# A change to a kernel

A Trainium2 kernel in raw Bass. Each change is traced through the code before it is run; then its result is given, and at the end why.

## The inputs

The reference program's inputs, by name, type and shape:

~~~text
L0_attn_a_x: float32 [8, 512, 256]
L0_attn_a_Wq: float32 [256, 256]
L0_attn_a_bq: float32 [256]
L0_attn_a_Wk: float32 [256, 256]
L0_attn_a_bk: float32 [256]
L0_attn_a_Wv: float32 [256, 256]
L0_attn_a_bv: float32 [256]
L0_attn_a_Wo: float32 [256, 256]
L0_attn_a_bo: float32 [256]
L0_attn_b_scale1: float32 [256]
L0_attn_b_scale2: float32 [256]
L0_attn_b_wq: float32 [256, 256]
L0_attn_b_wk: float32 [256, 256]
L0_attn_b_wv: float32 [256, 256]
L0_attn_b_wg1: float32 [16, 256]
L0_attn_b_bg1: float32 [16]
L0_attn_b_wg2: float32 [256, 16]
L0_attn_b_bg2: float32 [256]
L0_attn_b_wog: float32 [256, 256]
L0_attn_b_bog: float32 [256]
L0_attn_b_wo: float32 [256, 256]
L0_attn_b_w_gate: float32 [1024, 256]
L0_attn_b_w_up: float32 [1024, 256]
L0_attn_b_w_down: float32 [256, 1024]
L0_ffn_router_w: float32 [16, 256]
L0_ffn_router_b: float32 [16]
L0_ffn_w1: float32 [1024, 256]
L0_ffn_b1: float32 [1024]
L0_ffn_w2: float32 [256, 1024]
L0_ffn_b2: float32 [256]
~~~

## The kernel

This version passes the check below. Parts that the changes do not touch are left out, as marked.

~~~python
from contextlib import ExitStack
import concourse.bass as bass
from concourse import mybir
ALU = mybir.AluOpType
ACT = mybir.ActivationFunctionType
AX_X = mybir.AxisListType.X
F32 = mybir.dt.float32
F32R = mybir.dt.float32r
BF16 = mybir.dt.bfloat16
P = 128
B, L, D = 8, 512, 256
H, DH = 16, 16
NC = D // P
NT = L // P
HU = P // DH
NPAIR = HU // 2
NMS = NPAIR * NT
HG = 4
OR = DH + 1
KEEP = max(1, min(L, int(0.6 * L)))
DROP = L - KEEP
# ... lines 22 to 26 left out
QS = 0.25
PASSES = ((0, 0), (0, 1), (1, 0))
VZ_STRIDE = 1160
PT_BUFS = 4
DVE_LINKS = 18
DVE_LINKS_B = 50
# ... lines 33 to 39 stand in the diff
def tasks_of(b_last, g):
    if not b_last:
        return TASKS[g]
    return [t for t in TASKS[g] if t in (("V", "O0", "mx", "O1") if g == 0 else ("O0", "O1"))]
def per_batch(kinds):
    return sum(t in kinds for g in (0, 1) for t in TASKS[g])
def constant_wait(eng, const):
    eng.wait_ge(const["ready"], const["count"])
class Link:
    def __init__(self, eng, sem, const):
        self.eng, self.sem, self.const, self.base, self.n = eng, sem, const, 0, 0
    def __call__(self, ins, alone=False):
        ins.then_inc(self.sem, 1)
        self.n += 1
        self.eng.wait_ge(self.sem, self.base + self.n)
# ... lines 55 to 57 left out
    def enter(self, i, per):
        self.start, self.per = self.n + self.base, per
        self.base, self.n = self.start + per * i, 0
    def leave(self, times):
        assert self.n == self.per, (self.n, self.per)
# ... lines 63 to 68 stand in the diff
    xT_lo = sb("xT_lo", [P, NC, L], F32R)
    xT_parts = (xT_hi, xT_lo)
    q_st = [sb(f"q_st{i}", [P, NPAIR, L], F32R) for i in range(2)]
# ... lines 72 to 77 stand in the diff
    mx = sb("mx", [P, NT, HU], F32)
    ksum = sb("ksum", [P, 2], F32)
    kmean = sb("kmean", [P, HU], F32)
    kmean_w = [sb(f"kmean_w{i}", [P, P], F32R) for i in range(2)]
    mean_sb = [sb(f"mean{i}", [HU, L], F32) for i in range(2)]
    m_hi = sb("m_hi", [HU, L], F32R)
    m_lo = sb("m_lo", [HU, L], F32R)
    sp_u = sb("sp_u", [HU, L], F32)
    spars = sb("spars", [P, L], F32)
    race = sb("race", [P, PADS + L], F32)
# ... lines 88 to 94 stand in the diff
    ve = sb("ve", [P, NT], F32)
    rstd = sb("rstd", [P, NT], F32)
    stage = [oa[:, NC * n:NC * (n + 1), :] for n in range(3)]
    w_q = [sb(f"wq_a{i}", [P, NC, D], F32R) for i in range(2)]
    w_k = [sb(f"wk_a{i}", [P, NC, D], F32R) for i in range(2)]
    w_o = [sb(f"wo_a{i}", [P, NC, D], F32R) for i in range(2)]
    w_v = sb("wv_a", [P, NC, D], F32)
# ... lines 102 to 104 left out
    bv_all = sb("bv_all", [P, D], F32)
    bo_all = sb("bo_all", [P, D], F32)
# ... lines 107 to 109 left out
    o_bank, misc = bank[6], bank[7]
    w_in, w_ready = sem("w_in"), sem("w_ready")
    stage_in = [sem(f"stage_in{n}") for n in range(3)]
    x_loaded, x_next, xn_ready = sem("x_loaded"), sem("x_next"), sem("xn_ready")
    var_ready, rstd_ready = sem("var_ready"), sem("rstd_ready")
    xT_ready, xT_split = sem("xT_ready"), sem("xT_split")
    hi_ready, lo_ready = sem("hi_ready"), sem("lo_ready")
    st_in = [sem(f"st_in{j}") for j in range(NPAIR)]
    kmean_ready, mean_ready = sem("kmean_ready"), sem("mean_ready")
    v_ready = sem("v_ready")
    s_done, max_done = sem("s_done"), sem("max_done")
    sT_done, exp_done, pT_free = sem("sT_done"), sem("exp_done"), sem("pT_free")
    oT_ready = sem("oT_ready")
    task_done, task_free = sem("task_done"), sem("task_free")
    m_ready, m_in, sp_in = sem("m_ready"), sem("m_in"), sem("sp_in")
    sp_out = sem("sp_out")
    sel_ready, selT_done, selT_ready = sem("sel_ready"), sem("selT_done"), sem("selT_ready")
    pool_init, dve_init = sem("pool_init"), sem("dve_init")
    dve_link = sem("dve_link")
# ... lines 129 to 133 left out
    def sp(eng):
        ld = lambda out, in_, s: eng.dma_start(out, in_).then_inc(s, 16)
        ld(x_in[:, :, :], dram["x"][0].rearrange("(t p) c -> p t c", p=P), x_loaded)
        for n, name in enumerate(("Wq", "Wk", "Wo")):
            ld(stage[n], dram[name].rearrange("(c p) n -> p c n", p=P), stage_in[n])
# ... lines 139 to 148 stand in the diff
                               src[(2 * j + e) * DH:(2 * j + e + 1) * DH, :].bitcast(F32), st_in[j])
        def m_rows(w, buf):
            eng.wait_ge(m_ready, w + 1)
            for e in range(2):
                for r, src in enumerate((m_hi, m_lo)):
                    at = 64 * e + 3 * DH + r
                    ld(q_st[buf][at:at + 1, :, :].bitcast(F32), src[e::2, :].bitcast(F32), m_in)
            ld(dram["spars"][bass.ds(w * HU, HU), :], sp_u[:, :], sp_out)
        eng.wait_ge(dve_init, 2)
        for w in range(2):
# ... lines 159 to 177 stand in the diff
        step(B - 1, 0, True)
        step(B - 1, 1, True)
        eng.wait_ge(sp_out, 16 * 2 * B)
        ld(spars[:, :], dram["spars"][:, :], sp_in)
    def pool(eng):
# ... lines 183 to 185 left out
        g.affine_select(out=head_of[:, :], in_=head_of[:, :], compare_op=ALU.is_ge, fill=0.0,
                        base=0, pattern=[[-DH, HU]], channel_multiplier=1).then_inc(pool_init, 1)
        eng.wait_ge(pool_init, 2)
        g.affine_select(out=head_of[:, :], in_=head_of[:, :], compare_op=ALU.is_ge, fill=0.0,
                        base=DH - 1, pattern=[[DH, HU]], channel_multiplier=-1).then_inc(pool_init, 1)
# ... lines 191 to 194 left out
        for buf in range(2):
            g.memset(vz[buf][:, :, :], 0.0).then_inc(pool_init, 1)
        eng.wait_ge(pool_init, 5)
        for buf in range(2):
            for gr in range(HU // HG):
                at = gr * HG * P + DH
                ones = vz[buf][:, :, at:at + HG * (P + OR)].rearrange("p t (h c) -> p t h c", c=P + OR)
                last = g.memset(ones[:, :, :, 0:1], 1.0)
        last.then_inc(pool_init, 1)
        g.memset(q_st[1][:, :, :].bitcast(F32), 0.0).then_inc(pool_init, 1)
        g.memset(k_st[1][:, :, :].bitcast(F32), 1.0).then_inc(pool_init, 1)
        with eng.Fori(0, B - 1) as b:
# ... lines 207 to 209 left out
    def dve(eng):
        v = nc.vector
        link = Link(eng, dve_link, const)
        def layer_norm(i):
            if isinstance(i, int):
# ... lines 215 to 223 left out
            v.tensor_scalar(ve[:, :], mv[:, :, 1], LN_EPS, None, ALU.add).then_inc(var_ready, 1)
# ... lines 225 to 231 left out
            c = no
            eng.wait_ge(xT_ready, i + 1)
            link(v.tensor_copy(xT_hi[:, c, :], xT[:, c, :]))
            v.tensor_tensor(xT_lo[:, c, :], xT[:, c, :], xT_hi[:, c, :].bitcast(F32),
                            ALU.subtract).then_inc(xT_split, 1)
# ... lines 237 to 244 stand in the diff
            link(v.tensor_reduce(ksum[:, 0:1], misc[:, :], AX_X, ALU.add))
            link(v.tensor_tensor(ksum[:, 1:2], ksum[:, 0:1], bkL[:, g:g + 1], ALU.add))
            link(v.tensor_scalar(kmean[:, :], head_of[:, :], ksum[:, 1:2], 1.0 / L, ALU.mult, ALU.mult))
            link(v.tensor_copy(kmean_w[0][:, 0:HU], kmean[:, :]))
            v.tensor_tensor(kmean_w[1][:, 0:HU], kmean[:, :], kmean_w[0][:, 0:HU].bitcast(F32),
                            ALU.subtract).then_inc(kmean_ready, 1)
        def values(g, no):
            eng.wait_ge(task_done, no + 1)
            for gr in range(HU // HG):
                at = gr * HG * P
                out = vz[g][:, :, at:at + HG * (P + OR)].rearrange(
                    "p t (h c) -> p t h c", c=P + OR)[:, :, :, 0:DH]
                cols = slice(gr * HG * DH, (gr + 1) * HG * DH)
                src = misc[:, :].rearrange("p (t c) -> p t c", t=NT)[:, :, cols].rearrange(
                    "p t (h d) -> p t h d", d=DH)
                bias = bv_all[:, g * P:(g + 1) * P][:, cols].rearrange("p (h d) -> p h d", d=DH)
                last = v.tensor_tensor(out, src, bias.unsqueeze(1).to_broadcast([P, NT, HG, DH]), ALU.add)
# ... lines 262 to 266 left out
        def maxima(w, no, par):
            eng.wait_ge(task_done, no + 1)
            if not (isinstance(w, int) and w == 0):
                eng.wait_ge(m_in, 64 * w)
                eng.wait_ge(sp_out, 16 * w)
            link(v.tensor_scalar(m_hi[:, :], misc[0:HU, :], -1.0, None, ALU.mult))
            v.scalar_tensor_tensor(m_lo[:, :], misc[0:HU, :], -1.0, m_hi[:, :].bitcast(F32),
                                   ALU.mult, ALU.subtract)
            eng.wait_ge(mean_ready, w + 1)
            v.tensor_tensor(sp_u[:, :], misc[0:HU, :], mean_sb[par][:, :],
                            ALU.subtract).then_inc(m_ready, 1)
        def outputs(b, g, gr, no):
            eng.wait_ge(task_done, no + 1)
            src = misc[:, 0:NT * HG * OR].rearrange("p (t h c) -> p t h c", t=NT, h=HG)
            link(v.reciprocal(rden[:, :, :], src[:, :, :, DH]))
            at = g * P + gr * HG * DH
            out = oa[:, bass.ts(b, NT), at:at + HG * DH].rearrange("p t (h d) -> p t h d", h=HG)
            v.tensor_tensor(out, src[:, :, :, 0:DH],
                            rden[:, :, :].unsqueeze(3).to_broadcast([P, NT, HG, DH]),
# ... lines 286 to 292 left out
        v.memset(k_st[0][:, :, :].bitcast(F32), 1.0).then_inc(dve_init, 1)
# ... lines 294 to 296 left out
        v.tensor_scalar(bkL[:, :], bk[:, :], float(L), None, ALU.mult)
# ... lines 298 to 301 left out
        v.memset(q_st[0][:, :, :].bitcast(F32), 0.0).then_inc(dve_init, 1)
        for t in kmean_w:
            v.memset(t[:, :].bitcast(F32), 0.0)
        eng.wait_ge(pool_init, 3)
        low(0, 0, 0)
        low(1, 0, 0)
        v.memset(rden[:, :, :], 1.0).then_inc(pT_free, PT_BUFS)
        v.memset(mean_sb[1][:, :], 0.0).then_inc(exp_done, 1)
        v.memset(m_hi[:, :].bitcast(F32), 0.0).then_inc(oT_ready, 1)
        v.memset(sp_u[:, :], 0.0).then_inc(task_free, 1)
# ... lines 312 to 322 stand in the diff
        def step(b, g, last):
            u = 2 * b + g
            n = 0
            todo = tasks_of(last, g)
            for m in range(NMS):
# ... lines 328 to 334 left out
                for t in todo:
# ... lines 336 to 338 left out
                    if t == "V":
                        values(1 - g, no).then_inc(v_ready, 1)
                    elif t[0] == "X":
                        split_x(int(t[1]), 2 * (b + 1) + int(t[1]))
                    elif t in "QK":
                        low("QK".index(t), u + 2, g)
                    elif t[0] == "O":
                        outputs(b, g, int(t[1]), no)
                    elif t == "mx":
# ... lines 348 to 351 left out
        with eng.Fori(0, B - 1) as b:
# ... lines 353 to 355 left out
            link.leave(B - 1)
        step(B - 1, 0, True)
        step(B - 1, 1, True)
# ... lines 359 to 368 left out
    def act(eng):
        a = nc.scalar
        a.dma_start(bq[:, :], dram["bq"]).then_inc(w_in, 16)
        a.dma_start(bk[:, :], dram["bk"]).then_inc(w_in, 16)
        def x_out(c, no):
            eng.wait_ge(task_done, no + 1)
            a.activation(xT[:, c, :], misc[:, :], ACT.Copy).then_inc(xT_ready, 1)
# ... lines 376 to 385 stand in the diff
            a.activation(mean_sb[par][:, :], misc[0:HU, :], ACT.Copy).then_inc(mean_ready, 1)
        def o_out(u, gr):
            eng.wait_ge(pT_free, PT_BUFS + NMS * u + NMS // 2 * (gr + 1))
            a.activation(oT[gr][:, :], o_bank[:, :], ACT.Copy).then_inc(oT_ready, 1)
        def exps(u, m):
# ... lines 391 to 402 left out
        def step(b, g, last):
            u = 2 * b + g
            todo = tasks_of(last, g)
            for m in range(NMS):
                exps(u, m)
                for t in todo:
# ... lines 409 to 413 left out
                    elif t in "QK":
                        high("QK".index(t), u + 2, g, no)
                    elif t == "mean":
                        mean_out(g, no)
                    elif t[0] == "O":
                        o_out(u, int(t[1]))
        with eng.Fori(0, B - 1) as b:
            step(b, 0, False)
            step(b, 1, False)
        step(B - 1, 0, True)
        step(B - 1, 1, True)
    def pe(eng):
        t_ = nc.tensor
        def x_task(c):
            for t in range(NT):
                last = t_.transpose(misc[:, t * P:(t + 1) * P], xn[:, t, c * P:(c + 1) * P], ident[:, :])
            last.then_inc(task_done, 1)
        def qk_task(which, g):
            w = (w_q, w_k)[which]
            n = 0
            for c in range(NC):
                for i, k in PASSES:
                    last = t_.matmul(misc[:, :], w[i][:, c, g * P:(g + 1) * P], xT_parts[k][:, c, :],
                                     start=n == 0, stop=n == NC * len(PASSES) - 1)
                    n += 1
            last.then_inc(task_done, 1)
        def v_task(g):
            for t in range(NT):
                for c in range(NC):
# ... lines 443 to 451 stand in the diff
            for t in range(NT):
                last = t_.transpose(misc[0:HU, t * P:(t + 1) * P], mx[:, t, :], ident[:, :])
            last.then_inc(task_done, 1)
        def o_task(gr):
            n = HG * OR
            for t in range(NT):
                last = t_.transpose(misc[:, t * n:(t + 1) * n], oT[gr][0:n, t * P:(t + 1) * P],
                                    ident[0:n, 0:n])
            last.then_inc(task_done, 1)
        def scores(n, i, buf):
            j, qt = divmod(i, NT)
            if not (isinstance(n, int) and n == 0):
                eng.wait_ge(max_done, n)
            for e in range(2):
                last = t_.matmul(bank[e][:, :],
                                 q_st[buf][64 * e:64 * e + 3 * DH, j, qt * P:(qt + 1) * P],
                                 k_st[buf][64 * e:64 * e + 3 * DH, j, :], start=True, stop=True)
            last.then_inc(s_done, 1)
        def scores_T(m, buf):
            j, kt = divmod(m, NT)
            for e in range(2):
                last = t_.matmul(bank[2 + 2 * (m % 2) + e][:, :],
                                 k_st[buf][64 * e:64 * e + 64, j, kt * P:(kt + 1) * P],
                                 q_st[buf][64 * e:64 * e + 64, j, :], start=True, stop=True)
            last.then_inc(sT_done, 1)
        def products(m, g):
            j, kt = divmod(m, NT)
            half = NMS // 2
            for e in range(2):
                h = 2 * j + e
                last = t_.matmul(o_bank[:, :], vz[g][:, kt, h * P:(h + 1) * P], pT[m % PT_BUFS][:, e, :],
# ... lines 483 to 489 left out
        eng.wait_ge(xT_ready, 2)
        eng.wait_ge(w_ready, 1)
        eng.wait_ge(xT_split, 2)
        qk_task(0, 0)
        eng.wait_ge(w_ready, 2)
# ... lines 495 to 513 stand in the diff
        eng.wait_ge(mean_ready, 2)
        eng.wait_ge(max_done, NMS)
        mx_task()
        eng.wait_ge(m_in, 64)
        scores_T(0, 0)
        def step(b, g, last):
            u = 2 * b + g
            n = 0
            todo = tasks_of(last, g)
            for m in range(NMS):
                count = 0 if last and g == 1 else SCORES_AT[m]
                for k in range(count):
                    if k == 1:
                        continue
                    if n % NT == 0:
                        eng.wait_ge(st_in[n // NT], 16 * 12 * (u + 2))
                    scores(NMS * (u + 1) + n, n, 1 - g)
                if m < NMS - 1:
                    eng.wait_ge(exp_done, NMS * u + m + 1)
                    scores_T(m + 1, g)
                elif not (last and g == 1):
                    eng.wait_ge(exp_done, NMS * u + m + 1)
                    eng.wait_ge(m_in, 64 * (u + 2))
                    scores_T(0, 1 - g)
                if m != NMS - 1:
# ... lines 539 to 542 left out
                if m == 0:
                    eng.wait_ge(v_ready, u + 1)
                if m % (NMS // 2) == 0:
                    eng.wait_ge(oT_ready, 2 * u + m // (NMS // 2) + 1)
                products(m, g)
                if m == NMS - 1:
                    task(b, last, g, "O1")
                if count == 2:
                    if (n + 1) % NT == 0:
                        eng.wait_ge(st_in[(n + 1) // NT], 16 * 12 * (u + 2))
                    scores(NMS * (u + 1) + n + 1, n + 1, 1 - g)
                n += count
        def task(b, last, g, t):
            u = 2 * b + g
            todo = tasks_of(last, g)
            at = todo.index(t)
            prev = todo[at - 1] if at else "O1"
            if prev[0] == "O":
                eng.wait_ge(task_free, 2 * u + (2 if at else 1))
            elif prev == "V":
                eng.wait_ge(v_ready, u + 2)
            elif prev == "X0":
                eng.wait_ge(xT_ready, 2 * (b + 1) + 1)
            elif prev == "X1":
                eng.wait_ge(xT_ready, 2 * (b + 1) + 2)
            elif prev == "Q":
                eng.wait_ge(lo_ready, 2 * (u + 2) + 1)
            elif prev == "K":
                eng.wait_ge(kmean_ready, u + 3)
            elif prev == "mean":
                eng.wait_ge(mean_ready, u + 3)
            elif prev == "mx":
# ... lines 575 to 577 left out
            elif t[0] == "X":
                if t == "X0":
                    eng.wait_ge(xn_ready, b + 2)
                x_task(int(t[1]))
            elif t in "QK":
                eng.wait_ge(xT_split, 2 * (b + 2))
# ... lines 584 to 590 stand in the diff
            else:
                gr = int(t[1])
                eng.wait_ge(oT_ready, 2 * u + gr + 2)
                o_task(gr)
        eng.wait_ge(m_ready, 1)
        with eng.Fori(0, B - 1) as b:
            step(b, 0, False)
            step(b, 1, False)
        step(B - 1, 0, True)
        step(B - 1, 1, True)
        eng.wait_ge(sel_ready, 1)
        for t in range(NT):
            last = t_.transpose(bank[0][:, t * P:(t + 1) * P], sel[:, t * P:(t + 1) * P], ident[:, :])
        last.then_inc(selT_done, 1)
    return locals()
def project(nc, dram, sb, ps, sem, const, A):
    xi = [A["x_in"], sb("x_in2", [P, NT, D], F32)]
    om = [A["xn"], sb("xn2", [P, NT, D], F32)]
    hi = [A["xT_hi"], sb("xT_hi2", [P, NC, L], F32R)]
    lo = [A["xT_lo"], sb("xT_lo2", [P, NC, L], F32R)]
    oa, selT, bo_all, w_o, ident = A["oa"], A["selT"], A["bo_all"], A["w_o"], const["ident"]
    x_in, x_biased = sem("p_x_in"), sem("p_x_biased")
    masked, tr_done, hi_ready, lo_ready = sem("p_masked"), sem("p_tr_done"), sem("p_hi"), sem("p_lo")
    prod_done, x1_ready, x1_out = sem("p_prod"), sem("p_x1_ready"), sem("p_x1_out")
    def sp(eng):
        with eng.Fori(0, B // 2) as i:
# ... lines 617 to 622 left out
        eng.wait_ge(x1_out, 32 + 16 * B)
    def pool(eng):
        with eng.Fori(0, B // 2) as i:
            for p in range(2):
                eng.wait_ge(x_in, 32 * (i + 1))
                nc.gpsimd.tensor_tensor(xi[p][:, :, :], xi[p][:, :, :],
                                        bo_all[:, :].unsqueeze(1).to_broadcast([P, NT, D]),
                                        ALU.add).then_inc(x_biased, 1)
    def dve(eng):
        v = nc.vector
        v.memset(const["tiny"][:, 0:1], 0.0).then_inc(x1_out, 32)
        with eng.Fori(0, B // 2) as i:
            for p in range(2):
                b = 2 * i + p
                v.tensor_tensor(om[p][:, :, :].rearrange("p t (h d) -> p t h d", h=H),
                                oa[:, bass.ts(b, NT), :].rearrange("p t (h d) -> p t h d", h=H),
                                selT[:, :, bass.ts(b, H)].unsqueeze(3).to_broadcast([P, NT, H, DH]),
                                ALU.mult).then_inc(masked, 1)
            for p in range(2):
                b = 2 * i + p
                for c in range(NC):
                    eng.wait_ge(hi_ready, NC * b + c + 1)
                    v.tensor_tensor(lo[p][:, c, :], ps[:, 2 * p + c, :], hi[p][:, c, :].bitcast(F32),
                                    ALU.subtract).then_inc(lo_ready, 1)
            for p in range(2):
# ... lines 648 to 650 left out
                for k in range(2):
                    rows = xi[p][:, 2 * k:2 * k + 2, :]
                    last = v.tensor_tensor(rows, ps[:, 4 + 2 * p + k, :].rearrange("p (t c) -> p t c", t=2),
                                           rows, ALU.add)
                last.then_inc(x1_ready, 1)
    def act(eng):
        with eng.Fori(0, B // 2) as i:
            for p in range(2):
                for c in range(NC):
                    eng.wait_ge(tr_done, NC * (2 * i + p) + c + 1)
                    nc.scalar.activation(hi[p][:, c, :], ps[:, 2 * p + c, :], ACT.Copy).then_inc(hi_ready, 1)
    def pe(eng):
        t_ = nc.tensor
        eng.wait_ge(A["selT_ready"], 1)
        with eng.Fori(0, B // 2) as i:
            for p in range(2):
                eng.wait_ge(masked, 2 * i + p + 1)
                for c in range(NC):
                    for t in range(NT):
                        last = t_.transpose(ps[:, 2 * p + c, t * P:(t + 1) * P],
                                            om[p][:, t, c * P:(c + 1) * P], ident[:, :])
                    last.then_inc(tr_done, 1)
            for p in range(2):
                eng.wait_ge(lo_ready, NC * (2 * i + p + 1))
                for t in range(NT):
                    n = 0
                    for c in range(NC):
                        for a, w in PASSES:
                            last = t_.matmul(ps[:, 4 + 2 * p + t // 2, (t % 2) * D:(t % 2 + 1) * D],
                                             (hi, lo)[a][p][:, c, t * P:(t + 1) * P], w_o[w][:, c, :],
# ... lines 681 to 684 left out
PB = L // 8
NBLK = L // PB
T8 = B
# ... lines 688 to 706 left out
def block_part(nc, dram, sb, ps, sem, const):
# ... lines 708 to 710 left out
    w1, w2 = two("w1", [P, NC, HID]), two("w2", [P, NM, D])
    w_gate, w_up, w_down = two("w_gate", [P, NC, HID]), two("w_up", [P, NC, HID]), two("w_down", [P, NM, D])
    w_q, w_k, w_v, w_og, w_o = (two(n, [P, NC, D]) for n in ("wq_b", "wk_b", "wv_b", "wog_b", "wo_b"))
    w_r, w_g1, w_g2 = two("w_r", [P, NC, P]), two("w_g1", [P, NC, P]), two("w_g2", [P, D])
    b1, bg2, s1, s2 = sb("b1", [P, NM], F32), sb("bg2", [P, NC], F32), sb("s1", [P, NC], F32), sb("s2", [P, NC], F32)
    rb, bg1 = sb("rb", [NE, 1], F32), sb("bg1", [NE, 1], F32)
    b2_all, bog_all = sb("b2_all", [P, D], F32), sb("bog_all", [P, D], F32)
    expand = sb("expand", [P, HID], BF16)
    head_sum = sb("head_sum", [P, P], F32)
    x = [sb(f"x{s}", [P, NT, D], F32) for s in range(2)]
    tok = [sb(f"tok{s}", [P, NT, D], F32) for s in range(2)]
    xT = [two(f"xT_b{s}", [P, NC, L]) for s in range(2)]
    hf = [[sb(f"hf{s}{k}", [P, L], F32) for k in range(2)] for s in range(2)]
    h = [[[sb(f"h{s}{k}{a}", [P, L], F32R) for a in range(2)] for k in range(2)] for s in range(2)]
    maskT = [sb(f"maskT{s}", [P, L], BF16) for s in range(2)]
# ... lines 726 to 735 left out
    y = sb("y", [P, NT, D], F32)
    oT = sb("oT_b", [P, NC, L], F32)
    sq_rows = oT[:, :, :].rearrange("p a (b c) -> p (a b) c", c=D)
    gT = two("gT", [P, L])
    mu, var, rs = (sb(n, [P, NT * H], F32) for n in ("mu", "var", "rs"))
    rinv = sb("rinv", [P, NT], F32)
    qT, kT, vT, aT = (sb(n, [P, NC, L], F32) for n in ("qT", "kT", "vT", "aT"))
    og = kT[:, :, :].rearrange("p a (b c) -> p (a b) c", c=D)
    pr = [sb(f"pr{c}", [P, L], F32) for c in range(NC)]
    w = hf[0][1]
    stage = [t[:, :, :].rearrange("p a b -> p (a b)") for t in (qT, vT)]
    def site(name, *kinds):
        return {k: sem(f"{name}_{k}") for k in kinds}
    tr_kinds = ("src", "tr", "hi", "lo")
    ffn_kinds = ("dm", "var", "rstd", "biased", "rt", "lt", "lg", "mk", "mt", "mtb", "up", "relu", "hh", "hl", "dn", "out") + tr_kinds
    F = [site("ffn0", *ffn_kinds), site("ffn1", *ffn_kinds)]
    Z = site("z", "var", "rstd", "ss", "rn", "ghs", "out", "cv", "og", "ogb", "ogs", *tr_kinds)
    R = site("rec", "kd", "pr", "hs", "w")
    O = site("o", "os", "ot", "var", "rs", "wo", *tr_kinds)
    G = site("g", "dm", "pd", "xy", "ss", "rn", "gate", "silu", "up", "hh", "hl", "dn", "out", *tr_kinds)
    ACC = [0, 4]
    RING = [2, 6]
    x_in, x_out = sem("b_x_in"), sem("b_x_out")
    stage_in = [sem(f"b_stage_in{k}") for k in range(2)]
    stage_hi, stage_lo = sem("b_stage_hi"), sem("b_stage_lo")
    small_in, b_init = sem("b_small_in"), sem("b_init")
    b_cleared = sem("b_cleared")
    dve_link = sem("b_dve_link")
# ... lines 764 to 771 left out
    for name, ws in (("wq", w_q), ("wk", w_k), ("wv", w_v), ("wog", w_og), ("wo", w_o)):
        pieces.append((dram[name].rearrange("(c p) n -> p c n", p=P), NC * D, [t[:, :, :] for t in ws]))
    for name, ws in (("rw", w_r), ("wg1", w_g1)):
        pieces.append((dram[name].rearrange("(c p) n -> p c n", p=P), NC * NE, [t[:, :, 0:NE] for t in ws]))
    pieces.append((dram["wg2"], D, [t[0:NE, :] for t in w_g2]))
    def staged(n):
        src, cols, ws = pieces[n]
# ... lines 779 to 785 left out
    def sp(eng):
# ... lines 787 to 789 left out
        for n, (src, _, _) in enumerate(pieces):
            if n >= 2:
                eng.wait_ge(stage_lo, n - 1)
            ld(staged(n), src, stage_in[n % 2])
# ... lines 794 to 812 left out
    def pool(eng):
# ... lines 814 to 819 left out
        for out, base, pattern, mult in (
                (expand[:, :], 0, [[1, HID]], -HID // NE), (expand[:, :], HID // NE - 1, [[-1, HID]], HID // NE),
                (hs3, 0, [[-DH, HU], [0, DH]], 1), (hs3, DH - 1, [[DH, HU], [0, DH]], -1)):
# ... lines 823 to 829 left out
        def power(src, dst, half, wait, done, i):
            eng.wait_ge(wait, i + 1)
            g.tensor_tensor(dst, src, half, ALU.pow).then_inc(done, 1)
        def std(s, S, i):
            power(ve[s][:, :], rstd[s][:, :], minus_half[:, 0:NT], S["var"], S["rstd"], i)
        def ffn_ln(i, s):
            std(s, F[s], i)
            eng.wait_ge(F[s]["src"], i + 1)
            g.tensor_tensor(x[s][:, :, :], x[s][:, :, :], b2_all[:, :].unsqueeze(1).to_broadcast([P, NT, D]),
                            ALU.add).then_inc(F[s]["biased"], 1)
# ... lines 840 to 849 left out
        def hand_over(i):
            if not (isinstance(i, int) and i == 0):
                eng.wait_ge(F[1]["out"], i)
            g.tensor_tensor(x[1][:, :, :], x[0][:, :, :], y[:, :, :], ALU.add).then_inc(G["xy"], 1)
        def low_h(i, s, m, S, done):
            eng.wait_ge(S[done], NM * i + m + 1)
            hi, lo = h[s][m % 2]
            g.tensor_tensor(lo[:, :], hf[s][m % 2][:, :], hi[:, :].bitcast(F32), ALU.subtract).then_inc(S["hl"], 1)
        parts = {"f0.ln": lambda i: ffn_ln(i, 0), "f1.ln": lambda j: ffn_ln(j, 1), "z.ln": lambda i: std(0, Z, i),
                 "z.rms": lambda i: power(ve[0][:, :], rstd[0][:, :], plus_half[:, 0:NT], Z["ss"], Z["rn"], i),
                 "o.rms": out_rms, "o.x": hand_over}
        for t in range(T8 - 1):
            parts[f"rec{t}"] = lambda i, t=t: rec(i, t + 1)
        for m in range(NM):
            parts[f"f0.m{m}"] = lambda i, m=m: low_h(i, 0, m, F[0], "relu")
            parts[f"f1.m{m}"] = lambda j, m=m: low_h(j, 1, m, F[1], "relu")
            parts[f"g.m{m}"] = lambda j, m=m: low_h(j, 1, m, G, "hh")
        run(eng, parts)
    def run(eng, parts, link=None, per=0):
        for name in STREAM0:
            if name in parts:
                parts[name](0)
        with eng.Fori(1, NBLK) as i:
            if link:
                link.enter(i - 1, per)
            for name in MERGED:
                if name in parts:
                    parts[name](i if name in STREAM0 else i - 1)
            if link:
                link.leave(NBLK - 1)
        for name in STREAM1:
            if name in parts:
                parts[name](NBLK - 1)
    def dve(eng):
# ... lines 884 to 897 left out
        def layer_norm(i, s, out, S):
# ... lines 899 to 904 left out
            v.tensor_scalar(ve[s][:, :], mv[s][:, :, 1], LN_EPS, None, ALU.add).then_inc(S["var"], 1)
# ... lines 906 to 910 left out
        def rms_norm(i, squares, out, S):
            link(v.tensor_tensor(squares, y[:, :, :], y[:, :, :], ALU.mult))
            v.tensor_reduce(ve[0][:, :], squares, AX_X, ALU.add).then_inc(S["ss"], 1)
            eng.wait_ge(S["rn"], i + 1)
            link(v.tensor_scalar(ve[0][:, :], rstd[0][:, :], float(D) ** -0.5, RMS_EPS, ALU.mult, ALU.add))
# ... lines 916 to 918 left out
            last.then_inc(S["src"], 1)
        def low(i, s, S, scale=None):
            for c in range(NC):
                eng.wait_ge(S["hi"], NC * i + c + 1)
                v.scalar_tensor_tensor(xT[s][1][:, c, :], ps[:, RING[s] + c, :],
                                       1.0 if scale is None else scale[:, c:c + 1],
                                       xT[s][0][:, c, :].bitcast(F32), ALU.mult, ALU.subtract).then_inc(S["lo"], 1)
        def add_down(i, s, S, out=None):
            out = out or x[s]
            eng.wait_ge(S["dm"], NM * (i + 1))
            for k in range(2):
                rows = x[s][:, 2 * k:2 * k + 2, :]
                last = v.tensor_tensor(out[:, 2 * k:2 * k + 2, :],
                                       ps[:, ACC[s] + k, :].rearrange("p (t c) -> p t c", t=2), rows, ALU.add)
            return last
        def ffn_ln(i, s):
            if s == 0:
                eng.wait_ge(x_in, 32 * (i + 1))
                if not isinstance(i, int):
                    eng.wait_ge(x_out, 32 * i)
            layer_norm(i, s, tok[s], F[s]).then_inc(F[s]["src"], 1)
        def choose(i, s):
            S = F[s]
# ... lines 942 to 961 left out
        def f1_end(j):
            eng.wait_ge(F[1]["biased"], j + 1)
            if isinstance(j, int):
# ... lines 965 to 981 left out
        def rec(i, t):
# ... lines 983 to 985 left out
            for s in (2 * t, 2 * t + 1):
# ... lines 987 to 997 left out
                last = v.tensor_reduce(out, w[:, 0:PB * (t + 1)].rearrange("p (s n) -> p n s", n=PB), AX_X, ALU.add)
# ... lines 999 to 1002 left out
        def og_out(i):
            eng.wait_ge(O["os"], i + 1)
            for k in range(2):
                eng.wait_ge(Z["og"], 2 * i + k + 1)
                last = v.tensor_tensor(og[:, 2 * k:2 * k + 2, :],
                                       ps[:, ACC[0] + k, :].rearrange("p (t c) -> p t c", t=2),
                                       bog_all[:, :].unsqueeze(1).to_broadcast([P, 2, D]), ALU.add)
            last.then_inc(Z["ogb"], 1)
        tokh = tok[0][:, :, :].rearrange("p t (h d) -> p (t h) d", d=DH)
        def o_mean(i):
            for k in range(2):
                eng.wait_ge(O["ot"], 2 * i + k + 1)
                last = v.tensor_reduce(mu[:, 2 * k * H:2 * (k + 1) * H],
                                       ps[:, ACC[0] + k, :].rearrange("p (g d) -> p g d", d=DH), AX_X, ALU.add)
            link(last)
            link(v.tensor_scalar(mu[:, :], mu[:, :], 1.0 / DH, None, ALU.mult))
            for k in range(2):
                part = slice(2 * k * H, 2 * (k + 1) * H)
                last = v.tensor_tensor(tokh[:, part, :], ps[:, ACC[0] + k, :].rearrange("p (g d) -> p g d", d=DH),
                                       mu[:, part].unsqueeze(2).to_broadcast([P, 2 * H, DH]), ALU.subtract)
            link(last)
        def o_ln(i):
            sqh = sq_rows.rearrange("p t (h d) -> p (t h) d", d=DH)
            link(v.tensor_tensor(sqh, tokh, tokh, ALU.mult))
            link(v.tensor_reduce(var[:, :], sqh, AX_X, ALU.add))
            v.tensor_scalar(var[:, :], var[:, :], 1.0 / DH, LN_EPS, ALU.mult, ALU.add).then_inc(O["var"], 1)
# ... lines 1029 to 1034 left out
            link(v.scalar_tensor_tensor(rs[:, :], mu[:, :], 1.5, rs[:, :], ALU.add, ALU.mult))
            v.tensor_tensor(tokh, tokh, rs[:, :].unsqueeze(2).to_broadcast([P, NT * H, DH]),
                            ALU.mult).then_inc(O["src"], 1)
        def o_add(i):
            for k in range(2):
                eng.wait_ge(O["wo"], 2 * i + k + 1)
                rows = y[:, 2 * k:2 * k + 2, :]
                last = v.tensor_tensor(rows, ps[:, ACC[0] + k, :].rearrange("p (t c) -> p t c", t=2), rows, ALU.add)
            link(last)
        def o_rms(i):
            if not (isinstance(i, int) and i == 0):
                eng.wait_ge(F[1]["tr"], NC * i)
            rms_norm(i, sq_rows, tok[1], G)
        def gated(j, m):
            eng.wait_ge(G["silu"], NM * j + m + 1)
            eng.wait_ge(G["up"], NM * j + m + 1)
            buf = hf[1][m % 2][:, :]
            v.tensor_tensor(buf, ps[:, RING[1] + 1, :], buf, ALU.mult).then_inc(G["pd"], 1)
# ... lines 1053 to 1055 left out
            v.tensor_copy(h[1][m % 2][0][:, :], buf).then_inc(G["hh"], 1)
        parts = {"f0.ln": lambda i: ffn_ln(i, 0), "f0.T": lambda i: low(i, 0, F[0]), "f0.lg": lambda i: choose(i, 0),
                 "f0.end": f0_end, "z.ln": lambda i: link(layer_norm(i, 0, y, Z)),
                 "z.rms": lambda i: rms_norm(i, tok[0][:, :, :], tok[0], Z), "z.T": lambda i: low(i, 0, Z, s1),
                 "z.o0": gate_in, "og": og_out, "o.mean": o_mean, "o.ln": o_ln, "o.T": lambda i: low(i, 0, O),
                 "o.wo": o_add, "o.rms": o_rms, "g.T": lambda j: low(j, 1, G, s2),
                 "g.end": g_end, "f1.ln": lambda j: ffn_ln(j, 1),
                 "f1.T": lambda j: low(j, 1, F[1]), "f1.lg": lambda j: choose(j, 1), "f1.end": f1_end}
        for t in range(T8):
            parts[f"rec{t}"] = lambda i, t=t: rec(i, t)
        for m in range(NM):
            parts[f"g.m{m}"] = lambda j, m=m: gated(j, m)
        eng.wait_ge(b_init, 6)
        eng.wait_ge(b_cleared, 1)
        run(eng, parts, link, DVE_LINKS_B)
    def act(eng):
# ... lines 1072 to 1077 left out
        def high(i, s, S, scale=None):
            for c in range(NC):
                eng.wait_ge(S["tr"], NC * i + c + 1)
                out, src = xT[s][0][:, c, :], ps[:, RING[s] + c, :]
                if scale is None:
                    a.activation(out, src, ACT.Copy).then_inc(S["hi"], 1)
                else:
                    a.activation(out, src, ACT.Identity, scale=scale[:, c:c + 1]).then_inc(S["hi"], 1)
        def logits(i, s):
            eng.wait_ge(F[s]["rt"], i + 1)
            a.activation(logT[s], ps[0:NE, RING[s], :], ACT.Identity, bias=rb[:, :]).then_inc(F[s]["lt"], 1)
# ... lines 1089 to 1091 left out
        def relu(i, s, m):
# ... lines 1093 to 1095 left out
            src, bias = ps[:, RING[s] + m % 2, :], b1[:, m:m + 1]
            a.activation(hf[s][m % 2][:, :], src, ACT.Relu, bias=bias)
            if m >= 2:
                eng.wait_ge(F[s]["dm"], NM * i + m - 1)
            a.activation(h[s][m % 2][0][:, :], src, ACT.Relu, bias=bias).then_inc(F[s]["relu"], 1)
        def projection(i, n):
            eng.wait_ge(Z["out"], NOUT * i + n + 1)
            src = ps[:, RING[0] + n % 2, :]
            if n == 0:
                ins = a.activation(hf[0][0][0:NE, :], src[0:NE, :], ACT.Silu, bias=bg1[:, :])
            elif n < 7:
                c, k = divmod(n - 1, 3)
                ins = a.activation((kT, qT, vT)[k][:, c, :], src, ACT.Copy)
            else:
                ins = a.activation(aT[:, n - 7, :], src, ACT.Sigmoid, bias=bg2[:, n - 7:n - 6], scale=1.0 / GATE_TEMP)
# ... lines 1111 to 1122 left out
        parts = {"z.T": lambda i: high(i, 0, Z, s1), "og": og_silu, "o.ln": deviation, "o.T": lambda i: high(i, 0, O),
                 "g.T": lambda j: high(j, 1, G, s2)}
        for s in range(2):
            parts[f"f{s}.T"] = lambda i, s=s: high(i, s, F[s])
            parts[f"f{s}.rt"] = lambda i, s=s: logits(i, s)
            parts[f"f{s}.mk"] = lambda i, s=s: mask_out(i, s)
            for m in range(NM):
                parts[f"f{s}.m{m}"] = lambda i, s=s, m=m: relu(i, s, m)
        for n in range(NOUT):
            parts[f"z.o{n}"] = lambda i, n=n: projection(i, n)
        for m in range(NM):
            parts[f"g.m{m}"] = lambda j, m=m: silu(j, m)
        eng.wait_ge(b_init, 6)
        eng.wait_ge(small_in, 16 * NSMALL)
        run(eng, parts)
    def pe(eng):
        t_ = nc.tensor
        def transposed(i, s, S):
            eng.wait_ge(S["src"], i + 1)
            for c in range(NC):
                for t in range(NT):
                    last = t_.transpose(ps[:, RING[s] + c, t * P:(t + 1) * P], tok[s][:, t, c * P:(c + 1) * P],
                                        ident[:, :])
                last.then_inc(S["tr"], 1)
        def channels(bank, ws, m, s, close=True):
            n = 0
            for c in range(NC):
                for a, k in PASSES:
                    last = t_.matmul(ps[:, bank, :], ws[a][:, c, m * P:(m + 1) * P], xT[s][k][:, c, :],
# ... lines 1152 to 1154 left out
        def rows(ws, done):
            for t in range(NT):
                n = 0
                for c in range(NC):
                    for a, k in PASSES:
                        last = t_.matmul(ps[:, ACC[0] + t // 2, (t % 2) * D:(t % 2 + 1) * D],
# ... lines 1161 to 1163 left out
                if t % 2:
                    last.then_inc(done, 1)
        def down(i, s, m, ws, S):
            eng.wait_ge(S["hl"], NM * i + m + 1)
            for t in range(NT):
                for n, (a, k) in enumerate(PASSES):
                    last = t_.matmul(ps[:, ACC[s] + t // 2, (t % 2) * D:(t % 2 + 1) * D],
# ... lines 1171 to 1174 left out
        def router(i, s):
            eng.wait_ge(F[s]["lo"], NC * (i + 1))
            channels(RING[s], w_r, 0, s).then_inc(F[s]["rt"], 1)
        def logits(i, s):
            constant_wait(eng, const)
            eng.wait_ge(F[s]["lt"], i + 1)
            for t in range(NT):
                last = t_.transpose(ps[:, RING[s] + 1, t * NE:(t + 1) * NE], logT[s][:, t * P:(t + 1) * P],
                                    ident[0:NE, 0:NE])
            last.then_inc(F[s]["lg"], 1)
        def masks(i, s):
            eng.wait_ge(F[s]["mk"], i + 1)
            for t in range(NT):
                last = t_.transpose(ps[0:NE, RING[s], t * P:(t + 1) * P], mask[s][:, t, :], ident[:, :])
            last.then_inc(F[s]["mt"], 1)
        def ffn(i, s, m):
# ... lines 1191 to 1196 left out
            t_.matmul(ps[:, bank, :], expand[:, m * P:(m + 1) * P], maskT[s][:, :],
# ... lines 1198 to 1201 left out
        def projection(i, n):
            if n == 0:
                eng.wait_ge(Z["lo"], NC * (i + 1))
# ... lines 1205 to 1213 left out
            for k, (a, b) in enumerate(PASSES):
                last = t_.matmul(ps[:, bank, :], w_g2[a][:, c * P:(c + 1) * P], gT[b][:, :],
                                 start=k == 0, stop=k == len(PASSES) - 1)
            last.then_inc(Z["out"], 1)
        def rec(i, t):
            for s in (2 * t, 2 * t + 1):
# ... lines 1220 to 1223 left out
                t_.matmul(ps[:, RING[0] + c, 0:PB * (t + 1)], head_sum[:, :], pr[c][:, 0:PB * (t + 1)],
# ... lines 1225 to 1227 left out
        def o_back(i):
            eng.wait_ge(O["os"], i + 1)
            eng.wait_ge(Z["ogb"], i + 1)
            for t in range(NT):
                for c in range(NC):
                    at = (t % 2) * D + c * P
                    last = t_.transpose(ps[:, ACC[0] + t // 2, at:at + P], oT[:, c, t * P:(t + 1) * P], ident[:, :])
                if t % 2:
                    last.then_inc(O["ot"], 1)
        def o_wo(i):
            eng.wait_ge(O["lo"], NC * (i + 1))
            rows(w_o, O["wo"])
        def gated(j, m):
            if m == 0:
                eng.wait_ge(G["lo"], NC * (j + 1))
# ... lines 1243 to 1250 left out
        parts = {"z.T": lambda i: transposed(i, 0, Z), "o.mean": o_back, "o.T": lambda i: transposed(i, 0, O),
                 "o.wo": o_wo, "g.T": lambda j: transposed(j, 1, G), "g.end": lambda j: down(j, 1, NM - 1, w_down, G)}
        for s in range(2):
            parts[f"f{s}.T"] = lambda i, s=s: transposed(i, s, F[s])
            parts[f"f{s}.rt"] = lambda i, s=s: router(i, s)
            parts[f"f{s}.lg"] = lambda i, s=s: logits(i, s)
            parts[f"f{s}.mk"] = lambda i, s=s: masks(i, s)
            parts[f"f{s}.end"] = lambda i, s=s: down(i, s, NM - 1, w2, F[s])
            for m in range(NM):
                parts[f"f{s}.m{m}"] = lambda i, s=s, m=m: ffn(i, s, m)
        for n in range(NOUT):
            parts[f"z.o{n}"] = lambda i, n=n: projection(i, n)
        for t in range(T8):
            parts[f"rec{t}"] = lambda i, t=t: rec(i, t)
        for m in range(NM):
            parts[f"g.m{m}"] = lambda j, m=m: gated(j, m)
# ... lines 1267 to 1269 left out
        run(eng, parts)
    return locals()
def build(nc, dram):
    ctx = ExitStack()
    with ctx:
        sb = lambda name, shape, dt: ctx.enter_context(nc.sbuf_tensor(name, shape, dt))
        sem = lambda name: ctx.enter_context(nc.semaphore(name))
        ps = ctx.enter_context(nc.psum_tensor("ps", [P, 8, 512], F32))
# ... lines 1278 to 1280 left out
        const_ready = sem("const_ready")
        tiny = sb("tiny", [P, 2], F32)
        const = {"ident": ident, "minus_half": minus_half, "plus_half": plus_half, "ready": const_ready, "count": 5, "tiny": tiny}
        arena = ExitStack()
        sb_a = lambda name, shape, dt: arena.enter_context(nc.sbuf_tensor(name, shape, dt))
        with arena:
            A = attention(nc, ctx, dram, sb_a, ps, sem, const)
            A2 = project(nc, dram, sb_a, ps, sem, const, A)
        const["a_done"] = (A2["x1_out"], 32 + 16 * B)
        second = lambda name, shape, dt: ctx.enter_context(nc.sbuf_tensor(name, shape, dt))
        BB = block_part(nc, dram, second, ps, sem, const)
        block = ctx.enter_context(nc.Block())
# ... lines 1293 to 1336 left out
def kernel(**inputs):
# ... lines 1338 to 1343 left out
    for key, name in _NAMES.items():
# ... lines 1345 to 1347 left out
        elif key in _COLUMNS:
            a = a.reshape(-1, P).T
        elif key in _ONE_COLUMN:
# ... lines 1351 to 1354 left out
    out = nc.dram_tensor("out_dram", (B, L, D), F32, kind="ExternalOutput").ap()
# ... lines 1356 to 1364 left out
~~~

## The check

Each version is built for the chip and then run in the instruction-level simulator with its race detector on. The run must end, and the outputs must be finite and agree with the reference within bounds. A version can fail by a data race, a semaphore race, a deadlock, NaN or inf, wrong values, a read of memory that it has not written, or a refusal by the build. The simulator fills memory that was never written with NaN and refuses most reads of bytes that still belong to an earlier tile.

## Change 1, to the kernel above

~~~diff
--- before.py
+++ after.py
@@ -33,7 +33,6 @@
 TASKS = [["V", "X0", "X1", "Q", "K", "O0", "mean", "mx", "O1"],
          ["V", "Q", "K", "O0", "mean", "mx", "O1"]]
 TASKS_FIRST = ["X0", "X1", "Q0", "K0", "mean0", "V", "Q1", "K1", "mean1", "mx"]
-FIRST_AT = {"Q1": 13, "K1": 14, "mean1": 15}
 AT = {"V": 1, "X0": 3, "X1": 4, "Q": 6, "K": 7, "O0": 8, "mean": 9, "mx": 13, "O1": 15}
 SCORES_AT = [1, 1, 2, 1, 1, 2, 1, 1, 2, 1, 1, 2, 0, 0, 0, 0]
 assert sum(SCORES_AT) == NMS
@@ -63,6 +62,10 @@
         self.base, self.n = self.start + self.per * times, 0
 def attention(nc, ctx, dram, sb, ps, sem, const):
     x_in = sb("x_in", [P, NT, D], F32)
+    with ExitStack() as own:
+        own.enter_context(nc.sbuf_tensor("oa_first", [P, 2 * NT, D], F32))
+        first = [own.enter_context(nc.sbuf_tensor(f"first{n}", [P, L], F32R)) for n in range(4)]
+    oa = sb("oa", [P, B * NT, D], F32)
     xn = sb("xn", [P, NT, D], F32)
     xT = sb("xT", [P, NC, L], F32)
     xT_hi = sb("xT_hi", [P, NC, L], F32R)
@@ -72,6 +75,8 @@
     k_st = [sb(f"k_st{i}", [P, NPAIR, L], F32R) for i in range(2)]
     qk_hi = [sb(n, [P, L], F32R) for n in ("q_hi", "k_hi")]
     qk_lo = [sb(n, [P, L], F32R) for n in ("q_lo", "k_lo")]
+    def parts_of(w):
+        return (first[0:2], first[2:4]) if isinstance(w, int) and w == 1 else (qk_hi, qk_lo)
     vz = [sb(f"vz{i}", [P, NT, VZ_STRIDE], F32) for i in range(2)]
     pT = [sb(f"pT{i}", [P, 2, L], F32) for i in range(PT_BUFS)]
     oT = [sb(f"oT{i}", [P, L], F32) for i in range(2)]
@@ -88,7 +93,6 @@
     top8 = sb("top8", [P, 8], F32)
     sel = sb("sel", [P, L], F32)
     selT = sb("selT", [P, NT, P], F32)
-    oa = sb("oa", [P, B * NT, D], F32)
     rden = sb("rden", [P, NT, HG], F32)
     stat = sb("stat", [P, NT, 6], F32)
     mv = sb("mv", [P, NT, 2], F32)
@@ -139,10 +143,11 @@
         ld(w_v[:, :, :], dram["Wv"].rearrange("(c p) n -> p c n", p=P), w_in)
         ld(bv_all[:, :], dram["bv"].partition_broadcast(P), w_in)
         ld(bo_all[:, :], dram["bo"].partition_broadcast(P), w_in)
-        def stack(pairs, buf):
+        def stack(w, pairs, buf):
+            hi, lo = parts_of(w)
             for j in pairs:
-                for parts, dst in (((qk_hi[0], qk_hi[0], qk_lo[0]), q_st[buf]),
-                                   ((qk_hi[1], qk_lo[1], qk_hi[1]), k_st[buf])):
+                for parts, dst in (((hi[0], hi[0], lo[0]), q_st[buf]),
+                                   ((hi[1], lo[1], hi[1]), k_st[buf])):
                     for r, src in enumerate(parts):
                         for e in range(2):
                             ld(dst[64 * e + DH * r:64 * e + DH * r + DH, j, :].bitcast(F32),
@@ -159,19 +164,20 @@
             if w:
                 eng.wait_ge(pool_init, 8)
             eng.wait_ge(lo_ready, 2 * w + 2)
-            stack(range(NPAIR), w)
+            stack(w, range(NPAIR // 2 if w else NPAIR), w)
         m_rows(0, 0)
+        stack(1, range(NPAIR // 2, NPAIR), 1)
         def step(b, g, last):
             u = 2 * b + g
             if not last:
                 eng.wait_ge(lo_ready, 2 * (u + 2) + 2)
                 eng.wait_ge(sT_done, NMS * u + NMS // 2)
-                stack(range(NPAIR // 2), g)
+                stack(u + 2, range(NPAIR // 2), g)
             if not (last and g == 1):
                 m_rows(u + 1, 1 - g)
             if not last:
                 eng.wait_ge(sT_done, NMS * u + NMS)
-                stack(range(NPAIR // 2, NPAIR), g)
+                stack(u + 2, range(NPAIR // 2, NPAIR), g)
         with eng.Fori(0, B - 1) as b:
             step(b, 0, False)
             step(b, 1, False)
@@ -237,8 +243,9 @@
         def low(which, w, g):
             bias = (bq, bk)[which]
             eng.wait_ge(hi_ready, 2 * w + which + 1)
-            v.scalar_tensor_tensor(qk_lo[which][:, :], misc[:, :], bias[:, g:g + 1],
-                                   qk_hi[which][:, :].bitcast(F32), ALU.add,
+            hi, lo = parts_of(w)
+            v.scalar_tensor_tensor(lo[which][:, :], misc[:, :], bias[:, g:g + 1],
+                                   hi[which][:, :].bitcast(F32), ALU.add,
                                    ALU.subtract).then_inc(lo_ready, 1)
             if which == 0:
                 return
@@ -312,11 +319,9 @@
         v.memset(race[:, 0:PADS], BIG)
         eng.wait_ge(pool_init, 6)
         values(0, TASKS_FIRST.index("V")).then_inc(v_ready, 1)
+        low(0, 1, 1)
+        low(1, 1, 1)
         for i in range(NMS):
-            if i == FIRST_AT["Q1"]:
-                low(0, 1, 1)
-            elif i == FIRST_AT["K1"]:
-                low(1, 1, 1)
             score_max(i, i)
         split_weight(2, w_o, 1.0)
         maxima(0, TASKS_FIRST.index("mx"), 0)
@@ -376,10 +381,10 @@
         def high(which, w, g, no):
             bias = (bq, bk)[which]
             eng.wait_ge(task_done, no + 1)
-            if which == 0 and not (isinstance(w, int) and w == 0):
+            if which == 0 and not isinstance(w, int):
                 for j in range(NPAIR):
                     eng.wait_ge(st_in[j], 16 * 12 * w)
-            a.activation(qk_hi[which][:, :], misc[:, :], ACT.Identity,
+            a.activation(parts_of(w)[0][which][:, :], misc[:, :], ACT.Identity,
                          bias=bias[:, g:g + 1]).then_inc(hi_ready, 1)
         def mean_out(par, no):
             eng.wait_ge(task_done, no + 1)
@@ -443,9 +448,9 @@
                     last = t_.matmul(misc[:, t * P:(t + 1) * P], xT[:, c, t * P:(t + 1) * P],
                                      w_v[:, c, g * P:(g + 1) * P], start=c == 0, stop=c == NC - 1)
             last.then_inc(task_done, 1)
-        def mean_task():
+        def mean_task(w):
             for n, (i, k) in enumerate(PASSES):
-                last = t_.matmul(misc[:, :], kmean_w[i][:, :], (qk_hi[0], qk_lo[0])[k][:, :],
+                last = t_.matmul(misc[:, :], kmean_w[i][:, :], parts_of(w)[k][0][:, :],
                                  start=n == 0, stop=n == len(PASSES) - 1)
             last.then_inc(task_done, 1)
         def mx_task():
@@ -495,19 +500,16 @@
         eng.wait_ge(lo_ready, 1)
         qk_task(1, 0)
         eng.wait_ge(kmean_ready, 1)
-        mean_task()
+        mean_task(0)
         eng.wait_ge(mean_ready, 1)
         v_task(0)
+        eng.wait_ge(v_ready, 1)
+        qk_task(0, 1)
+        eng.wait_ge(lo_ready, 3)
+        qk_task(1, 1)
+        eng.wait_ge(kmean_ready, 2)
+        mean_task(1)
         for i in range(NMS):
-            if i == FIRST_AT["Q1"]:
-                eng.wait_ge(v_ready, 1)
-                qk_task(0, 1)
-            elif i == FIRST_AT["K1"]:
-                eng.wait_ge(lo_ready, 3)
-                qk_task(1, 1)
-            elif i == FIRST_AT["mean1"]:
-                eng.wait_ge(kmean_ready, 2)
-                mean_task()
             if i % NT == 0:
                 eng.wait_ge(st_in[i // NT], 16 * 12)
             scores(i, i, 0)
@@ -584,7 +586,7 @@
                 qk_task("QK".index(t), g)
             elif t == "mean":
                 eng.wait_ge(kmean_ready, u + 3)
-                mean_task()
+                mean_task(u + 2)
             elif t == "mx":
                 eng.wait_ge(max_done, NMS * (u + 2))
                 mx_task()
~~~

### Trace

1. Hunks in order.
 - FIRST_AT is removed.
 - `oa_first` (8 KiB per partition) and `first[0..3]` (2 KiB each) are allocated and released. `oa` (32 KiB) is then allocated at that place instead of after `selT`.
 - `parts_of(w)` gives `first` for the int w = 1 and `qk_hi`/`qk_lo` otherwise.
 - SP: `stack` takes w. For w = 1 only pairs 0 and 1 are stacked in the loop, and pairs 2 and 3 come after `m_rows(0, 0)`. Semaphores include `st_in[j]`, `lo_ready`, `m_ready`.
 - DVE: `low` uses `parts_of`. `low(0,1,1)` and `low(1,1,1)` move ahead of the `score_max` loop.
 - ACT: `high` writes `parts_of(w)`, and its `st_in` waits are skipped for every int w, so now also for w = 1.
 - PE: `mean_task(w)`; Q1, K1 and mean1 move ahead of the first scores loop.

2. Where do the `first` buffers lie? If the released space is handed out again from the same base, `oa_first` covers `oa` rows 0..7 (1 KiB each). `first[0]` is then rows 8-9, `first[1]` rows 10-11, `first[2]` rows 12-13 and `first[3]` rows 14-15. The weight staging is `stage = [oa[:, NC * n:NC * (n + 1), :] for n in range(3)]`, rows 0..5, so it misses them. `outputs(b, ...)` writes rows 4b..4b+3, so b = 2 and b = 3 overwrite `first`. Total space changes only by order, since 16 KiB sits inside 32 KiB. Using a handle after its release is already how `arena` works: it closes before the Block is made.

3. Are the last reads of `first` over before b = 2 writes there? The readers are `low(·,1,1)` on DVE itself, `mean_task(1)` on PE, and the stack(1) DMAs on SP. `mean_task(1)` precedes later `task_done` counts that `outputs` waits on. The DMAs bring `st_in[j]` to 384 in total, and at u = 0 PE waits `eng.wait_ge(st_in[n // NT], 16 * 12 * (u + 2))` = 384 for each j before scoring. ACT waits the same 384 in `high` for w = 2. Both come well before b = 2's `task_done`. The alias is ordered.

4. Bank `misc` under the new task order: V, Q1, K1, mean1, mx. PE does `v_task(0)`, then `wait_ge(v_ready, 1)`, so `values` has read `misc` before `qk_task(0, 1)`. `lo_ready` 3 precedes K1, since low(0,1) is the third increment. `kmean_ready` 2 precedes mean1. `mean_ready` 2 precedes `mx_task`. Task numbers from TASKS_FIRST are unchanged. No overlap of tasks on `misc`.

5. `kmean_w` is rewritten by low(1,1,1). Its earlier reader `mean_task(0)` comes before `v_task(0)` on PE, matmuls complete in program order, and DVE `values` waited on V's `task_done`. Closed.

6. Does the moved DVE code deadlock? DVE runs `values`, low(0,1), low(1,1), then `score_max(0)`. PE runs Q1, K1, mean1, then `scores(0)`. low(0,1) needs `hi_ready` 3 from ACT, whose `high(0,1)` needs Q1 only. K1 needs low(0,1). mean1 needs low(1,1). No cycle on these lines; ACT's startup calls are left out, though the task numbering fixes their needs. SP's second part, `m_rows(0, 0)`, needs `m_ready` 1, after 16 scores, which need `st_in[0..3]` ≥ 192, all issued by stack(0). PE's score for the next group then needs `st_in[2]` ≥ 384, issued after `m_rows(0, 0)`. This also progresses.

7. Removed waits: `for j in range(NPAIR): eng.wait_ge(st_in[j], 16 * 12 * w)` no longer runs for w = 1. Its visible purpose was to protect `qk_hi` from being overwritten while stack(0) reads it. Writing `first` makes that needless: `qk_hi` is next written by `high` for w = 2, which is not an int and waits 384. The memory side closes.

8. But did those waits also order anything else? `st_in[j]` is shared by stack(0) and stack(1). Each stack makes 2 destinations × 3 parts × 2 values of e = 12 DMAs per j, 192 counts. The first consumer is PE `eng.wait_ge(st_in[i // NT], 16 * 12)`, 192. Before the change `hi_ready` 3 came only after ACT had seen 192 on all four, so `lo_ready` 4, and with it stack(1), came after stack(0) had fully landed. PE also had K1 at i = 14, after the waits at i = 0, 4, 8 and 12.

9. After the change, what lies between stack(0)'s issue and stack(1)'s issue? On SP: `wait_ge(pool_init, 8)`, which is only the memsets, and `wait_ge(lo_ready, 4)`. `lo_ready` 4 comes from low(1,1,1) ← `hi_ready` 4 ← K1 ← `lo_ready` 3 ← Q1 ← `v_ready` 1 ← V ← mean0 ← `kmean_ready` 1. No printed link of that chain waits on any `st_in`. It starts from `lo_ready` 2, the same event that releases stack(0). So the 48 DMAs of stack(0) may be in flight when SP starts stack(1).

10. Run it: st_in[0] expects 192 from stack(0). Suppose one of its 12 DMAs has landed only in part, say 184 counts. stack(1) for j = 0 is issued and its early engine increments add 8. PE's wait for 192 at i = 0 passes with a stack(0) row group not yet in `q_st[0]` or `k_st[0]`, and `scores(0, 0, 0)` reads it. The same holds for st_in[1] at i = 4. Pairs 2 and 3 are safe: their stack(1) half follows `m_rows(0, 0)`, whose `m_ready` 1 follows PE's waits on st_in[2] and st_in[3].

11. Does being on one SP queue order them? The Trainium skill's DMA page states that completion is not FIFO per issuing engine, and that two DMAs in flight sharing a semaphore can meet a wait early. For HWDGE it adds that the sequencer writes the unused 16 − k increments at once; the 16-partition row groups keep k at 16 at most, but that gives no order either. So queue order does not close it.

12. Could PE's wait at i = 0 always precede stack(1)? PE reaches it after `kmean_ready` 2 and mean1, while `lo_ready` 4 is raised earlier in the same `low(1, 1, 1)`, before the ksum chain. SP is therefore free to issue stack(1) before PE even arrives. The ambiguity is present on the normal schedule.

13. Other places: in the loop, `high` gets a non-int w, and the wait for all four st_in at 192·w still separates generations. `mean_task(u + 2)` picks `qk_hi[0]`/`qk_lo[0]`, also for the symbolic w. Operands are F32R as before. No finding there.

14. Weighing: allocation, alias, bank order and progress hold. The one fault is that the skipped ACT wait was also what kept two generations of `st_in[0]` and `st_in[1]` increments apart, so the wait for 192 can be met by different increments. A premature read of `q_st[0]` would be the consequence. The forecast is a semaphore race reported at those waits; numeric results in one simulated order could well still be right.

Verdict before the run: it fails with a semaphore race (chance of passing: 12 in 100).

### Result

The version failed with a semaphore race.

~~~text
SemaphoreRace: SP (I-111) increments semaphore 115:st_in0 from 192 to 208 and is not ordered after PE (I-3358)'s wait for it >= 192, which can be met by SP (I-61) (incremented it to 16), SP (I-62) (incremented it to 32), SP (I-63) (incremented it to 48), SP (I-64) (incremented it to 64), SP (I-65) (incremented it to 80), SP (I-66) (incremented it to 96), SP (I-67) (incremented it to 112), SP (I-68) (incremented it to 128), SP (I-69) (incremented it to 144), SP (I-70) (incremented it to 160), SP (I-71) (incremented it to 176), SP (I-72) (incremented it to 192) and also by SP (I-62) (incremented it to 32), SP (I-63) (incremented it to 48), SP (I-64) (incremented it to 64), SP (I-65) (incremented it to 80), SP (I-66) (incremented it to 96), SP (I-67) (incremented it to 112), SP (I-68) (incremented it to 128), SP (I-69) (incremented it to 144), SP (I-70) (incremented it to 160), SP (I-71) (i
~~~

## Trying a fix

Steps 8 to 10 found it. I-61 to I-72 are `stack(0)`'s twelve `st_in[0]` increments, I-111 is `stack(1)`'s first, 192 to 208, and I-3358 is PE's wait for 192. SP must see 192 on `st_in[0]` and `st_in[1]` before `stack(1)`; the message is cut.

~~~diff
--- before.py
+++ after.py
@@ -164,4 +164,6 @@
             if w:
                 eng.wait_ge(pool_init, 8)
+                for j in range(NPAIR // 2):
+                    eng.wait_ge(st_in[j], 16 * 12)
             eng.wait_ge(lo_ready, 2 * w + 2)
             stack(w, range(NPAIR // 2 if w else NPAIR), w)
~~~

Each early increment of `stack(1)` is now ordered after all twelve increments that PE's wait counts. Pairs 2 and 3 already follow those waits through `m_ready`. SP waits only for DMAs it has issued, so no cycle arises, and every total stays as it was. The risk left is a fault that the first report hid, above all in the reuse of `first` under `oa` or in left-out startup lines; the printed orders argue against one. Chance of passing: 88 in 100.

The patched version passed the check.

The run confirms that with the two SP waits in place the version passes the whole check; the patched version was not run on a chip. The patch cures the fault and gives up only the overlap of `stack(1)` with the `stack(0)` DMAs of pairs 0 and 1. "SP must see 192" is too strong: separate semaphores would also do.

## Why change 1 failed

An increment that a wait for a count did not count is safe when it is ordered after that wait, or after the increments that the wait counted. The Trainium skill's DMA page gives the hardware side: with two DMAs in flight on one semaphore, the later one's early engine completions can fill the count.

Among the guards that protected these lines before the change: ACT's `high` waited for 192 on each `st_in[j]` for w = 1, and K1 ran at i = 14, after PE's own waits. On a chip (not run) `scores` could read `q_st[0]` or `k_st[0]` before it has landed.

The trace in hindsight. The forecast of a semaphore race was right. Steps 8 to 12 decided it. Step 14 says "the skipped ACT wait was also what kept two generations" apart; by step 8's own facts the place of K1 at i = 14, after PE's waits, ordered them too, and moving it was needed for the failure. Step 9 calls the `pool_init` wait "only the memsets"; the `head_of` `affine_select` calls raise it as well, though neither touches `st_in`. Step 6 leaned on left-out ACT startup lines. The printed part of the failing result names only st_in0, and the patch added both waits at once, so no run confirms the st_in[1] claim in step 10 by itself. The patched version keeps the aliased `first` buffers, which agrees with steps 2 and 3, though a pass does not show where the buffers lie.

To carry over. When work that increments a semaphore is moved ahead of a consumer's wait, or a wait in front of that work is removed, check whether an earlier batch on the same semaphore may still be in flight, and list every wait or issue position that formerly kept the two batches apart.
